# A change to a kernel

A Trainium2 kernel in raw Bass for eight cores. Each change is traced through the code before it is run; then its result is given, and at the end why.

## The inputs

From the reference program:

~~~python
kernel_name = 'mk_xattn_seq_d2_seqx_r4_b6f3cc'
~~~

The reference program's inputs, by name, type and shape, before any split over the cores:

~~~text
x: float32 [8, 512, 256]
ctx_1024: float32 [8, 1601, 256]
mask_SxS_fc0: float32 [512, 512]
L0_xattn_wq: float32 [256, 256]
L0_xattn_wk: float32 [256, 256]
L0_xattn_wv: float32 [256, 256]
L0_xattn_wo: float32 [256, 256]
L0_xattn_bo: float32 [256]
L0_xattn_gq: float32 [256]
L0_xattn_gkv: float32 [256]
L1_xattn_attn_ln_w: float32 [256]
L1_xattn_attn_ln_b: float32 [256]
L1_xattn_q_w: float32 [256, 256]
L1_xattn_q_b: float32 [256]
L1_xattn_k_w: float32 [256, 256]
L1_xattn_v_w: float32 [256, 256]
L1_xattn_v_b: float32 [256]
L1_xattn_o_w: float32 [256, 256]
L1_xattn_o_b: float32 [256]
L1_xattn_cross_ln_w: float32 [256]
L1_xattn_cross_ln_b: float32 [256]
L1_xattn_cq_w: float32 [256, 256]
L1_xattn_cq_b: float32 [256]
L1_xattn_ck_w: float32 [256, 256]
L1_xattn_cv_w: float32 [256, 256]
L1_xattn_cv_b: float32 [256]
L1_xattn_co_w: float32 [256, 256]
L1_xattn_co_b: float32 [256]
L1_xattn_mlp_ln_w: float32 [256]
L1_xattn_mlp_ln_b: float32 [256]
L1_xattn_fc1_w: float32 [1024, 256]
L1_xattn_fc1_b: float32 [1024]
L1_xattn_fc2_w: float32 [256, 1024]
L1_xattn_fc2_b: float32 [256]
~~~

## The kernel

This version passes the check below. Parts that the changes do not touch are left out, as marked.

~~~python
from contextlib import ExitStack
import concourse.bass as bass
import concourse.mybir as mybir
CORES = 8
P = 128
S, D = 512, 256
H, DH = 16, 16
KV = 1601
F = 1024
NHALF = 2
HQ = S // NHALF
HT = HQ // P
GH = 8
NG = H // GH
GW = GH * DH
VH = DH + 1
DC = D // P
FC = F // P
NQT = S // P
KVT = -(-KV // P)
SCALE = DH ** -0.5
EPS_RMS, EPS_LN = 1e-6, 1e-5
NPAR = 2
PW = P // NPAR
PB = GH // 2 // NPAR
NB = H // NPAR
CK_PARTS = [0, 0, 1]
CQ_PARTS = [0, 1, 0]
# ... lines 29 to 34 left out
K_PARTS = [0, 0, 0, 1, 1, 2]
Q_PARTS = [0, 1, 2, 0, 1, 0]
# ... lines 37 to 39 left out
PH = 4
NPASS = GH // PH
ST = 2
MAX_ROWS = PH * HT
HB = 512 // HQ
# ... lines 45 to 47 left out
NP = 2
# ... lines 49 to 72 left out
class Signal:
    def __init__(self, sem, unit=1):
        self.sem, self.unit, self.value = sem, unit, 0
    def next(self, times=1):
        self.value += self.unit * times
        return self.sem, self.value
class Use:
    def __init__(self, bank, reader, full, read, before):
        self.bank, self.reader, self.full, self.read, self.before = bank, reader, full, read, before
class Ring:
    def __init__(self, first, full, read):
        self.first, self.full, self.read = first, full, read
        self.count, self.last = 0, [None] * len(full)
# ... lines 86 to 89 left out
        self.last[i] = one.read
# ... lines 91 to 99 left out
        self.steps = -(-self.KT // ST)
L0, SELF, CROSS = Stage("L0", 0, KV, False), Stage("self", 1, S, True), Stage("cross", 2, KV, False)
# ... lines 102 to 110 left out
        self.st, self.half, self.first = STAGES[n // (NHALF * NG)], n // NG % NHALF, n % NG == 0
# ... lines 112 to 114 left out
        self.slot = n % NSLOT
UNITS = [Unit(n) for n in range(len(STAGES) * NHALF * NG)]
class Pass:
    def __init__(self, n):
        self.n, self.unit, self.part = n, UNITS[n // NPASS], n % NPASS
        self.st, self.half = self.unit.st, self.unit.half
# ... lines 121 to 124 left out
    def head(self, j):
        return self.part * PH + j
    def tiles(self, i):
        return range(i * ST, min(i * ST + ST, self.st.KT))
PASSES = [Pass(n) for n in range(len(UNITS) * NPASS)]
# ... lines 130 to 138 stand in the diff
    def __init__(self, step=None, fills=(), smalls=()):
        self.step, self.prev = step, None
        self.maxima, self.max_end, self.max_late = [], None, False
        self.mids, self.smalls, self.fills = [], list(smalls), list(fills)
        self.gelu, self.loads, self.hats = None, [], []
        self.act_loads = False
        self.times = 1
        self.norm_x, self.bias, self.start_x, self.bounds = False, False, False, False
    def jobs(self):
        return self.mids + self.smalls + self.fills
# ... lines 149 to 152 left out
def timeline():
    slots, at = [], {}
    def gap(*fills, smalls=()):
        slots.append(Slot(None, fills, smalls))
        return slots[-1]
    def steps(some):
# ... lines 159 to 162 left out
    def near(u, k):
        n = UNITS[u].st.steps
        return at[u * NPASS + k // n, k % n]
    def maxima(one, some):
        some = [x if isinstance(x, tuple) else (x, 1) for x in some]
        total, n, done, taken = sum(x for _, x in some), len(one.maxima), 0, 0
        for slot, weight in some:
# ... lines 170 to 178 left out
    def key(o, i):
# ... lines 180 to 190 left out
    key(1, 0).norm_x = True
# ... lines 192 to 200 left out
    gap(smalls=[Job("max", of=PASSES[0])]).loads += [("row", 0), ("row", 1), ("late", 0, 8)]
# ... lines 202 to 218 left out
    def lead(n):
        steps = PASSES[n].st.steps
# ... lines 221 to 228 left out
    for t, kind in ((0, "oT"), (2, "out"), (4, "hT"), (6, "k"), (8, "q")):
# ... lines 230 to 236 left out
    gap(cross_keys[3], smalls=[Job("sums", unit=UNITS[3])])
    gap(cross_keys[4], smalls=[Job("oT", L0, 1)])
    gap(*cross_keys[5:8], smalls=[Job("out", L0, 1)])
    gap(smalls=[Job("hT", L0, 1)])
    gap(smalls=[Job("k", L0, 1)])
    gap(smalls=[Job("q", L0, 1)]).loads += [("keys", SELF, 0, 0), ("self_ones",)]
# ... lines 243 to 245 left out
    gap(smalls=[Job("max", of=PASSES[8])])
# ... lines 247 to 265 left out
    near(7, 2).max_late = True
    for slot in slots[-7:]:
        slot.times = 1 if slot.fills else 2
    gap(smalls=[Job("max", of=PASSES[16])])
# ... lines 270 to 276 left out
    for u in (8, 9, 10):
        near(u + 1, 1).smalls.insert(0, Job("sums", unit=UNITS[u]))
    for t, job in ((3, Job("sums", unit=UNITS[7])), (5, Job("oT", SELF, 1)), (7, Job("out", SELF, 1)), (10, Job("hT", SELF, 1)),
                   (12, Job("q", SELF, 1))):
        near(8, t).smalls.append(job)
    near(9, 1).loads += [("queries", 10), ("queries", 11)]
    near(11, 0).smalls.append(Job("oT", CROSS, 0))
# ... lines 284 to 292 stand in the diff
    gap(Job("fc2", CROSS, 0, t=0))
    gap(Job("fc2", CROSS, 0, t=1), smalls=[Job("hT", CROSS, 1)])
    gap(*[Job("fc1", CROSS, 1, m=m) for m in range(0, FC, 2)])
    for i in range(HT):
        gap(Job("fc2", CROSS, 1, t=i))
    gap()
    for before, slot in zip(slots, slots[1:]):
        slot.prev = before.step
    return slots
def build(nc, a, out):
    ctx = ExitStack()
    with ctx:
        def sb(name, shape, dt=F32):
            return ctx.enter_context(nc.sbuf_tensor(name, shape, dt))
        def sem(name):
            return ctx.enter_context(nc.semaphore(name))
        def signal(name, unit=1):
            return Signal(sem(name), unit)
        def signals(name, n, unit=1):
# ... lines 312 to 332 left out
        x_cur = sb("x_cur", [P, NHALF, HT, D])
        x_res = sb("x_res", [P, NHALF, HT, D])
        x_hat = sb("x_hat", [P, HT, D])
        hT = sb("hT", [P, NHALF, DC, HQ])
# ... lines 337 to 347 left out
        q_bias = sb("q_bias", [P, DC])
        cross_bias = sb("cross_bias", [P, DC])
# ... lines 350 to 358 left out
        bound = sb("bound", [P, 2, 2 * DC])
# ... lines 360 to 362 left out
        total = sb("total", [P, 2])
        query_up = sb("query_up", [P, 2])
        score_scale = sb("score_scale", [P, 2])
        query_scale = sb("query_scale", [P, 2, DC])
        NTT = KVT + NQT
        neg_half = sb("neg_half", [P, NTT])
        stats = sb("stats", [P, NTT, 6])
        mean_var = sb("mean_var", [P, NTT, 2])
        spread = sb("spread", [P, 2, NTT])
# ... lines 372 to 377 stand in the diff
        neg_max = sb("neg_max", [P, MAX_ROWS])
        max_parts = sb("max_parts", [P, NPART * MAX_ROWS], BF16)
        max_rows = sb("max_rows", [NPART * MAX_ROWS, P], BF16)
        neg_parts = sb("neg_parts", [P, 2 * MAX_ROWS], F16)
        neg_rows = sb("neg_rows", [2 * MAX_ROWS, P], F16)
        recip = sb("recip", [P, HT, GH])
# ... lines 384 to 401 left out
        SC = {L0: 0, CROSS: 1}
        fc1 = mask_q.rearrange("p t k -> p (t k)").rearrange("p (c f) -> p c f", c=DC)
        fc2 = mask_k.rearrange("p t q -> p (t q)").rearrange("p (c d) -> p c d", c=FC)
# ... lines 405 to 409 left out
        psum = ctx.enter_context(nc.psum_tensor("psum", [P, 8, 512], F32))
# ... lines 411 to 414 left out
        small_ring = s_ring
        slots = timeline()
        masked, pool_masked, late_exp = signal("mask_added"), signal("mask_added_pool"), signal("masked_exp_done")
        pv_done = signal("weighted_sums_added")
# ... lines 419 to 424 stand in the diff
        stored_alone = [signals(f"tail_part_stored{i}_", NPART, 16) for i in range(NTP)]
        ring_size = {"c": NCP, "t": NTP, "x": NXP}
        hi_made = signal("first_part_made")
        bound_step, power_made, scale_step = signal("bound_step"), signal("power_made"), signal("scale_step")
        biased = signal("values_biased")
        hat_made, t_rstd_made, res_made = signal("tail_hat_made"), signal("tail_rstd_made"), signal("residual_made")
# ... lines 431 to 434 left out
        pv_at, done_at, max_at, ready_at, o_at, jobs = {}, {}, {}, {}, {}, {}
        ring_use, ring_last = {"c": 0, "t": 0, "x": 0}, {}
        slot_of, steps = {}, []
        for slot in slots:
# ... lines 439 to 455 left out
            for job in slot.jobs():
# ... lines 457 to 460 left out
                if job.split:
# ... lines 462 to 464 left out
                    if job.ring == "t":
                        job.proj = t_proj[:, i]
                        job.parts = (t_pairs if job.two else t_parts)[:, i]
                    else:
                        job.parts = (c_parts if job.ring == "c" else x_parts)[:, i]
                    job.ring_before = ring_last.get((job.ring, i))
                    if job.two:
                        job.hi_at, job.parts_at = hi_made.next(), parts_made.next()
# ... lines 473 to 481 stand in the diff
                    job.width = job.chunk[1] if job.kind == "key" else 512
                if job.kind in ("bound", "total"):
                    job.bound_at, job.power_at = bound_step.next(), power_made.next()
                if job.kind == "value" and job.st is CROSS or job.kind == "v":
                    job.biased_at = biased.next()
# ... lines 487 to 493 left out
        def the(kind, st, half=None):
            return jobs[kind, st, half][0]
        def sums_job(n):
            return [job for job in jobs["sums", None, None] if job.unit.n == n][0]
        def halves(st, half):
            n = st.index * NHALF + half - 1
            return (STAGES[n // NHALF], n % NHALF) if n >= 0 else None
        order = [("L0", 0), ("L0", 1)]
        for slot in slots:
# ... lines 503 to 518 left out
        bias_made, cross_biased = sem("query_bias_made"), sem("cross_bias_made")
# ... lines 520 to 522 left out
        queries_scaled = {st: sem(f"queries_scaled_{st.name}") for st in (L0, CROSS)}
        neg_hi_made = signal("neg_first_part_made")
        xn_made = sem("xn_made")
        self_ones, cross_ones = sem("ones_set_self"), [sem(f"ones_set_cross{g}") for g in range(NG)]
        y_stored = sem("y_stored")
# ... lines 528 to 533 stand in the diff
            eng.sem_inc(waited[name], 1)
        tile_src = [(c_tok[0:L0.rows[t], t, :], L0.rows[t]) for t in range(KVT)]
        tile_src += [(x_res[:, t // HT, t % HT, :], P) for t in range(NQT)]
        x_tiles = [[KVT + h * HT + t for t in range(HT)] for h in range(NHALF)]
        pieces = [x_tiles[0]] + T_GROUPS + [x_tiles[1]]
# ... lines 539 to 541 left out
        rstd_at = [rstd_made.next() for _ in pieces]
        hat_at = [piece_hat.next() for _ in pieces]
        early = [("w", "L0_xattn_wk"), ("w", "L0_xattn_wq"), ("col", "L0_xattn_gkv"), ("col", "L0_xattn_gq"), ("w", "L0_xattn_wv"),
                 ("row", "L0_xattn_gq"), ("row", "L0_xattn_bo")]
        first_loaded = {one: sem(f"loaded_{one[0]}_{one[1]}") for one in early}
# ... lines 547 to 560 left out
        def cut(slot, i, n=4):
            some = slot.maxima
            if slot.max_late:
                return some if i == n - 1 else []
            return some[-(-len(some) * i // n):-(-len(some) * (i + 1) // n)]
        def bank(use):
            return psum[:, use.bank]
# ... lines 568 to 570 left out
        with nc.Block() as block:
            @block.sync
            def _(sp):
# ... lines 574 to 580 left out
                def load_piece(i):
                    ts = pieces[i]
                    if i in PX:
                        h = PX.index(i)
                        sp.dma_start(x_res[:, h], a["x"][h * HQ:(h + 1) * HQ, :].rearrange("(t p) d -> p t d", p=P)).then_inc(piece_loaded[i], 16)
# ... lines 586 to 589 left out
                def load_keys(st, g, piece, some=range(len(K_PARTS))):
# ... lines 591 to 602 left out
                    for n, i in enumerate(some):
                        part = K_PARTS[i] if st is SELF else CK_PARTS[i % len(CK_PARTS)]
# ... lines 605 to 608 left out
                        if st is SELF:
                            h0 = g * GH + piece * PH
                            src = k_dram[st.index][part, h0 * DH:(h0 + PH) * DH, :].rearrange("(h d) t -> d h t", d=DH)
                            dst = keys_self[i * DH:(i + 1) * DH, h0:h0 + PH, :]
                        else:
# ... lines 614 to 616 left out
                            dst = keys(st)[row0:row0 + DH, g * GH // NPAR:(g + 1) * GH // NPAR, k0:k1]
# ... lines 618 to 631 left out
                def load_queries(unit):
# ... lines 633 to 636 left out
                    if unit.st is SELF:
                        for i in Q_ORDER:
                            part = Q_PARTS[i]
# ... lines 640 to 645 left out
                    for r in CQ_ORDER:
                        part = CQ_PARTS[r]
# ... lines 648 to 654 left out
                def store_parts(job):
                    if job.alone:
                        for part, made in enumerate(job.made_at):
                            sp.wait_ge(*made)
                            settle(sp, "sp")
                            if job.kind == "k":
                                dst = k_dram[SELF.index][part, :, job.half * HQ:(job.half + 1) * HQ].rearrange("(o p) t -> p o t", o=NG)
                            else:
                                dst = q_dram[job.st.index + 1][job.half][:, part]
# ... lines 664 to 668 left out
                    if job.kind == "key":
                        o, (c0, cw) = job.o, job.chunk
                        dst = k_dram[job.st.index][:, o * P:(o + 1) * P, c0:c0 + cw].rearrange("a p t -> p a t")
                        sp.dma_start(dst, job.parts[:, :, 0:cw]).then_inc(job.stored_at[0][0], 16)
                    else:
                        dst = q_dram[L0.index][job.half].rearrange("p a g t -> p (a g t)")
                        sp.dma_start(dst, job.parts.rearrange("p a t -> p (a t)")).then_inc(job.stored_at[0][0], 16)
                def load_max_rows(job):
                    unit, part = job.of.unit, job.of.part
                    sp.wait_ge(*job.use.read)
                    if unit.st is not SELF:
                        n = 2 * PB * HT
                        for e in range(NPAR):
                            d = queries_h[e * PW + KP:e * PW + KM, unit.slot, part * PB:(part + 1) * PB, :]
                            dst = bass.AP(tensor=d.tensor, offset=d.offset, ap=[list(d.ap[0]), [P, PB * HT], [1, P]])
# ... lines 684 to 686 left out
                    dst = bass.AP(tensor=d.tensor, offset=d.offset, ap=[list(d.ap[0]), [P, MAX_ROWS], [1, P]])
# ... lines 688 to 742 left out
            def _(pool):
# ... lines 744 to 802 left out
                    nc.gpsimd.tensor_tensor(x_res[:, h], x_cur[:, h], out_b["L0"].unsqueeze(1).broadcast_to([P, HT, D]),
                                            ALU.add).then_inc(res_made.sem, 1)
                def add_mask(slot, c):
                    one, i = slot.step
                    pool.wait_ge(*slot.uses[c].read)
                    dst = probs[:, slot.n % NP, c * 512:(c + 1) * 512].rearrange("p (j q) -> p j q", j=HB)
# ... lines 809 to 818 left out
                for slot in slots:
# ... lines 820 to 839 left out
                    for job in slot.fills:
                        if job.kind == "query0" and job.half:
                            start_x(job.half)
                        if job.kind == "v":
                            pool.wait_ge(*job.use.read)
                            for t in range(HT):
                                dst = values_self[:, :, job.half * HT + t, :, 0:DH]
                                last = nc.gpsimd.tensor_tensor(dst, dst, by_head(row["L1_xattn_v_b"]), ALU.add)
                            last.then_inc(biased.sem, 1)
                        if job.kind == "value" and job.st is CROSS:
                            pool.wait_ge(*job.use.read)
                            for i, t in enumerate(job.ts):
                                r = CROSS.rows[t]
                                dst = values_ctx[0:r, :, t, :, 0:DH]
                                last = nc.gpsimd.tensor_tensor(dst, dst, by_head(row["L1_xattn_cv_b"][0:r]), ALU.add)
                            last.then_inc(biased.sem, 1)
                    if slot.step and slot.step[0].n == 3 and slot.step[1] == 2:
# ... lines 857 to 859 left out
                        pool.wait_ge(*jobs["value", L0, None][-1].use.full)
# ... lines 861 to 873 left out
            def _(dve):
# ... lines 875 to 877 left out
                def start_norm(i):
# ... lines 879 to 892 left out
                    dve.wait_ge(*step_at[i][1])
                    nc.vector.tensor_tensor(spread[:, 0, t0:t1], mean_var[:, t0:t1, 0], mean_var[:, t0:t1, 0], ALU.mult).then_inc(norm_step.sem, 1)
                    dve.wait_ge(*step_at[i][2])
                    nc.vector.scalar_tensor_tensor(out=spread[:, 1, t0:t1], in0=spread[:, 0, t0:t1], scalar=EPS_RMS, in1=mean_var[:, t0:t1, 1],
# ... lines 897 to 902 stand in the diff
                            dve.wait_ge(*job.hi_at)
                            nc.vector.tensor_tensor(f, bank(job.use)[:, 0:cw], p[:, 0, :], ALU.subtract).then_inc(rest_step.sem, 1)
# ... lines 905 to 911 stand in the diff
                        dve.wait_ge(*job.second_at)
                        nc.vector.tensor_tensor(p[:, 2, :], f, p[:, 1, :], ALU.subtract).then_inc(parts_made.sem, 1)
                        return
                    dve.wait_ge(*job.hi_at)
                    if job.kind == "q":
                        nc.vector.tensor_tensor(job.parts[:, 1, :], job.proj, job.parts[:, 0, :], ALU.subtract).then_inc(parts_made.sem, 1)
                        return
                    b, s = bank(job.use), SC[job.st]
                    if job.kind == "key":
                        nc.vector.scalar_tensor_tensor(out=job.parts[:, 1, 0:cw], in0=b[:, 0:cw], scalar=key_scale[:, s, job.o:job.o + 1],
                                                       in1=job.parts[:, 0, 0:cw], op0=ALU.mult, op1=ALU.subtract).then_inc(parts_made.sem, 1)
# ... lines 923 to 928 left out
                    dve.wait_ge(*job.parts_at)
                    dve.sem_inc(job.use.read[0], 1)
                def power_of_two(ap):
                    i = ap.bitcast(I32)
                    nc.vector.tensor_scalar(i, i, POWER_OF_TWO, None, ALU.bitwise_and).then_inc(scale_step.sem, 1)
                    dve.wait_ge(*scale_step.next())
                def take_bound(job):
                    use, b, s = job.use, bank(job.use), SC[job.st]
                    dve.wait_ge(*use.full)
                    out_k, out_q = bound[:, s, 0:DC], bound[:, s, DC:2 * DC]
                    k_unit = D / K_BOUND ** 2
                    if job.st is L0:
                        nc.vector.tensor_scalar(out_q, b[:, DC:2 * DC], D * SCALE ** 2, None, ALU.mult).then_inc(scale_step.sem, 1)
                        dve.wait_ge(*scale_step.next())
                        nc.vector.tensor_scalar(out_k, b[:, 0:DC], k_unit, TINY, ALU.mult, ALU.add).then_inc(use.read[0], 1)
                    else:
                        nc.vector.tensor_scalar(token_max[:, 1:2], b[:, 2 * DC:2 * DC + 1], k_unit, None, ALU.mult).then_inc(scale_step.sem, 1)
                        dve.wait_ge(*scale_step.next())
                        nc.vector.tensor_scalar(out_k, b[:, 0:DC], token_max[:, 1:2], TINY, ALU.mult, ALU.add).then_inc(use.read[0], 1)
                    dve.wait_ge(*use.read)
                    dve.sem_inc(bound_step.sem, 1)
                def take_query_bound(job):
                    use, b, s = job.use, bank(job.use), SC[job.st]
                    dve.wait_ge(*use.full)
                    dve.wait_ge(vec_made, 6)
                    nc.vector.tensor_scalar(bias_sq[:, 1, :], bias_sq[:, 0, :], 2 * SCALE ** 2, None, ALU.mult).then_inc(scale_step.sem, 1)
                    dve.wait_ge(*scale_step.next())
                    nc.vector.scalar_tensor_tensor(out=bound[:, s, DC:2 * DC], in0=b[:, DC:2 * DC], scalar=4 * D * SCALE ** 2, in1=bias_sq[:, 1, :],
                                                   op0=ALU.mult, op1=ALU.add).then_inc(use.read[0], 1)
# ... lines 958 to 983 left out
                def take_maxima(some, steps):
                    for item in some:
                        use, st, half = item.use, item.of.st, item.of.half
                        c0, cw = st.chunks[item.chunk]
                        dve.wait_ge(*use.full)
                        dst = part_max[:, item.of.n % 2, item.col:item.col + 1]
                        if st.masked:
                            if item is first_self.maxima[0]:
                                dve.wait_ge(masks_loaded, 32)
                            settle(dve, "dve")
                            m = mask_q[:, half * HT + item.qt, c0:c0 + cw]
                            op = nc.vector.tensor_tensor_reduce(junk[:, use.bank - SB, 0:cw], bank(use)[:, 0:cw], m, 1.0, LOWEST, ALU.add, ALU.max, dst)
                        else:
                            op = nc.vector.tensor_reduce(dst, bank(use)[:, 0:cw], AX.X, ALU.max)
                        op.then_inc(use.read[0], 1)
                        if steps:
                            split_maxima(*steps.pop(0))
                def split_maxima(one, step):
# ... lines 1002 to 1010 left out
                    if one.st is not SELF:
                        neg = neg_max[:, :].rearrange("p (a x) -> p a x", a=NPAR)
                        hi, lo = [neg_parts[:, :].rearrange("p (a r x) -> p r a x", a=NPAR, r=2)[:, i] for i in range(2)]
                        if step == 1:
                            dve.wait_ge(*max_step.next())
                            nc.vector.tensor_scalar(hi, neg, 1.0 / MAX_UNIT, None, ALU.mult).then_inc(neg_hi_made.sem, 1)
                        if step == 2:
                            dve.wait_ge(*neg_hi_made.next())
# ... lines 1019 to 1021 left out
                    if step == 1:
                        dve.wait_ge(*max_step.next())
                        nc.vector.tensor_copy(max_parts[:, 0:n], neg_max[:, :]).then_inc(max_first.sem, 1)
                    if step == 2:
                        dve.wait_ge(*max_first.next())
                        nc.vector.tensor_tensor(neg_max[:, :], neg_max[:, :], max_parts[:, 0:n], ALU.subtract).then_inc(max_rest.sem, 1)
                    if step == 3:
                        dve.wait_ge(*max_rest.next())
                        nc.vector.tensor_copy(max_parts[:, n:2 * n], neg_max[:, :]).then_inc(max_second.sem, 1)
                    if step == 4:
                        dve.wait_ge(*max_second.next())
                        nc.vector.tensor_tensor(max_parts[:, 2 * n:3 * n], neg_max[:, :], max_parts[:, n:2 * n], ALU.subtract).then_inc(max_ready.sem, 1)
                def add_mask(slot, c):
                    one, i = slot.step
                    use = slot.uses[c]
                    dve.wait_ge(*use.full)
                    dst = bank(use).rearrange("p (j q) -> p j q", j=HB)
                    m = mask_k[:, one.tiles(i)[c // TB], one.half * HQ:(one.half + 1) * HQ]
# ... lines 1040 to 1046 stand in the diff
                        return
                    if job.kind in ("bound", "total"):
                        if job.st is CROSS:
                            (take_bound if job.kind == "bound" else take_total)(job)
                        return
                    if job.reader == "dve":
                        dve.wait_ge(*use.full)
# ... lines 1054 to 1060 left out
                    if job.kind == "sums":
# ... lines 1062 to 1064 left out
                        dve.wait_ge(*recip_made.next())
                        before = halves(unit.st, unit.half)
                        if before and unit.first:
                            dve.wait_ge(*the("oT", *before).use.full)
                        dst = o_tok[:, :, unit.g * GW:(unit.g + 1) * GW].rearrange("p t (j d) -> p t j d", j=GH)
                        nc.vector.tensor_tensor(dst, v[:, :, :, 0:DH], recip[:, :, :].unsqueeze(3).broadcast_to([P, HT, GH, DH]),
                                                ALU.mult).then_inc(use.read[0], 1)
                    if job.kind == "out":
                        dve.wait_ge(*res_at[job.st.name, job.half])
                        x = x_cur[:, job.half]
                        nc.vector.tensor_tensor(x, b.rearrange("p (t d) -> p t d", t=HT), x_res[:, job.half], ALU.add).then_inc(use.read[0], 1)
# ... lines 1076 to 1080 left out
                    if job.kind == "fc2":
                        dve.wait_ge(*res_at["mlp", job.half])
                        nc.vector.tensor_tensor(x_cur[:, job.half, job.t], b[:, 0:D], x_res[:, job.half, job.t], ALU.add).then_inc(use.read[0], 1)
                def tail_norm(job, step):
                    if step == 0:
                        dve.wait_ge(*job.use.read)
                        settle(dve, "dve")
                        for t in range(HT):
                            last = nc.vector.bn_stats(t_stats[:, t, :], x_cur[:, job.half, t, :])
                        last.then_inc(t_step.sem, 1)
                    if step == 1:
                        dve.wait_ge(*job.norm_at[0])
                        settle(dve, "dve")
                        for t in range(HT):
                            last = nc.vector.bn_aggr(t_mean_var[:, t, :], t_stats[:, t, :])
                        last.then_inc(t_step.sem, 1)
                    if step == 2:
                        dve.wait_ge(*job.norm_at[1])
                        nc.vector.tensor_scalar(t_spread[:, :], t_mean_var[:, :, 1], EPS_LN, None, ALU.add).then_inc(t_step.sem, 1)
                    if step == 3:
# ... lines 1101 to 1106 stand in the diff
                    for t in range(HT):
                        last = nc.vector.tensor_scalar(x_hat[:, t, :], x_cur[:, job.half, t, :], t_mean_var[:, t, 0:1], t_rstd[:, t:t + 1],
                                                       ALU.subtract, ALU.mult)
                    last.then_inc(hat_made.sem, 1)
# ... lines 1111 to 1128 left out
                deferred, split, norm, norms = [], None, None, [job for slot in slots for job in slot.jobs() if job.kind == "out"]
                for slot in slots:
                    if slot.norm_x:
                        start_norm(PX[1])
                    if slot.bias:
                        dve.wait_ge(w_late, 16 * n_late)
# ... lines 1135 to 1141 stand in the diff
                    while steps and not slot.maxima:
                        split_maxima(*steps.pop(0))
                    take_maxima(cut(slot, 0), steps)
                    for job in deferred:
                        rest(job)
                    for c in adds:
                        add_mask(slot, c)
# ... lines 1149 to 1163 stand in the diff
                            split_maxima(split, k)
                        split = None
                    for job in slot.late():
                        if job.reader == "dve":
                            small(job)
                        if job.kind == "out":
                            norm = job
                    deferred = slot.late()
            @block.scalar
            def _(act):
# ... lines 1174 to 1177 left out
                def exps(slot, slot_before, held):
                    one, i = slot.step
                    n = slot.n
                    if n >= NP:
                        act.wait_ge(*pv_at[steps[n - NP]])
# ... lines 1183 to 1186 left out
                    def exp(c):
                        use = slot.uses[c]
                        act.wait_ge(*slot.masked.get(c, use.full))
                        if one.st is SELF:
                            nc.scalar.activation(weights_of(c), bank(use)[0:rows_of(c)], ACT.Exp).then_inc(use.read[0], 1)
                        else:
                            r = rows_of(c)
                            nc.scalar.activation(weights_of(c), bank(use)[0:r], ACT.Exp,
                                                 scale=score_scale[0:r, SC[one.st]:SC[one.st] + 1]).then_inc(use.read[0], 1)
                    def copy(c):
                        use = slot.uses[c]
                        act.wait_ge(*use.full)
                        nc.scalar.activation(weights_of(c), bank(use)[0:rows_of(c)], ACT.Copy).then_inc(use.read[0], 1)
                    def mids():
                        for job in slot.mids:
                            work(job)
                    if slot.pooled:
# ... lines 1204 to 1208 left out
                        mids()
                        copy(b)
                        exp(2)
                        masked_exp(slot, a)
                    else:
# ... lines 1214 to 1228 stand in the diff
                    if job.kind == "xturn":
                        act.wait_ge(first_loaded["col", "L0_xattn_gq"], 16)
                        for c in range(DC):
                            last = nc.scalar.activation(hT[:, job.half, c, :], b[:, c * HQ:(c + 1) * HQ], ACT.Copy, scale=col["L0_xattn_gq"][:, c:c + 1])
                        last.then_inc(use.read[0], 1)
                    if job.kind == "turn":
                        act.wait_ge(first_loaded["col", "L0_xattn_gkv"], 16)
                        t0, t1 = job.ts[0] * P, min(job.ts[-1] * P + P, KV)
                        nc.scalar.activation(c_norm[:, job.c, t0:t1], b[:, 0:t1 - t0], ACT.Copy,
                                             scale=col["L0_xattn_gkv"][:, job.c:job.c + 1]).then_inc(use.read[0], 1)
                    if job.split:
                        if job.ring == "x" and job.ring_before is None:
                            act.wait_ge(mask_step, 2 * NPART * NQT)
                        if job.ring_before:
                            for at_ in job.ring_before:
                                act.wait_ge(*at_)
                        cw = job.width
# ... lines 1246 to 1266 stand in the diff
                            if job is jobs["key", job.st, None][0]:
                                act.wait_ge(keys_scaled[job.st], 1)
                            nc.scalar.activation(job.parts[:, 0, 0:cw], b[:, 0:cw], ACT.Copy,
                                                 scale=key_scale[:, SC[job.st], job.o:job.o + 1]).then_inc(hi_made.sem, 1)
                        else:
                            act.wait_ge(queries_scaled[L0], 1)
                            for o in range(DC):
                                last = nc.scalar.activation(job.parts[:, 0, o * HQ:(o + 1) * HQ], b[:, o * HQ:(o + 1) * HQ], ACT.Copy,
                                                            scale=query_scale[:, SC[L0], o:o + 1])
                            last.then_inc(hi_made.sem, 1)
# ... lines 1277 to 1287 left out
                    if job.kind == "oT":
                        before = halves(job.st, job.half)
                        if before:
                            act.wait_ge(*the("out", *before).use.full)
                        nc.scalar.activation(oT[:, :, :].rearrange("p c t -> p (c t)"), b, ACT.Copy).then_inc(use.read[0], 1)
                    if job.kind == "hT":
                        if job.st is L0:
                            act.wait_ge(*the("query0", L0, job.half).use.full)
                        else:
                            act.wait_ge(*the("q", STAGES[job.st.index - 1], job.half).use.full)
                        if job.st is SELF:
                            act.wait_ge(*the("v", L0, job.half).use.full)
                        for c in range(DC):
                            last = nc.scalar.activation(hT[:, job.half, c, :], b[:, c * HQ:(c + 1) * HQ], ACT.Identity,
                                                        bias=ln_b[job.st][:, c:c + 1], scale=ln_w[job.st][:, c:c + 1])
                        last.then_inc(use.read[0], 1)
                    if job.kind == "fc1":
                        for i in range(2):
# ... lines 1306 to 1311 stand in the diff
                    for t in pieces[i]:
                        src, r = tile_src[t]
                        last = nc.scalar.activation(src, src, ACT.Copy, scale=rstd[0:r, t:t + 1])
# ... lines 1315 to 1322 stand in the diff
                        exps(slot, last_masked, held)
                        held = []
# ... lines 1325 to 1331 stand in the diff
                            held.append(job)
                        else:
                            work(job)
                    if slot.act_loads:
                        for part in range(NPASS):
                            for i, k in enumerate(K_PARTS):
                                for h in range(NHALF):
                                    act.wait_ge(*the("k", L0, h).stored_at[k])
# ... lines 1340 to 1343 left out
                                nc.scalar.dma_start(keys_self[i * DH:(i + 1) * DH, h0:h0 + PH, :], src).then_inc(self_key_at[NG - 1, part][0], 16)
                    if slot.gelu is not None:
                        n = FC // 2
                        act.wait_ge(*jobs["fc1_early", CROSS, 0][(slot.gelu + 1) * n // 2 - 1].use.read)
# ... lines 1348 to 1350 left out
            def _(pe):
                loaded = set()
                pe.wait_ge(ident_made, 6)
                def pair_scores(slot, k):
# ... lines 1355 to 1362 left out
                    for b in range(HB):
                        j = one.part * PB + b
                        for e, use in enumerate(uses):
# ... lines 1366 to 1369 left out
                            if b == HB - 1:
                                mm.then_inc(use.full[0], 1)
# ... lines 1372 to 1417 left out
                def weighted_sums(one, i, which=range(ST)):
                    unit, st, of, part = one.unit, one.st, slot_of[one.n, i], one.part
# ... lines 1420 to 1632 left out
~~~

## The check

Each version is built for the chip and then run in the instruction-level simulator with its race detector on. The run must end, and the outputs must be finite and agree with the reference within bounds. A version can fail by a data race, a semaphore race, a deadlock, NaN or inf, wrong values, a read of memory that it has not written, or a refusal by the build. The simulator fills memory that was never written with NaN and refuses most reads of bytes that still belong to an earlier tile.

## Change 1, to the kernel above

~~~diff
--- before.py
+++ after.py
@@ -130,9 +130,10 @@
 class Job:
     def __init__(self, kind, st=None, half=None, **more):
         self.kind, self.st, self.half, self.more = kind, st, half, more
+        self.by_act = kind == "out" and st is SELF and half == 0
         self.split = kind in ("key", "query0", "q", "k")
         self.two = kind in ("key", "query0") or kind == "q" and st is SELF
-        self.reader = "dve" if kind in ("sums", "out", "max", "fc1_early", "fc2", "key", "query0", "query_bound", "bound", "total", "k") else "act"
+        self.reader = "dve" if kind in ("sums", "out", "max", "fc1_early", "fc2", "key", "query0", "query_bound", "bound", "total", "k", "q") else "act"
     def __getattr__(self, name):
         return self.more[name]
 class Slot:
@@ -284,9 +285,9 @@
     near(11, 2).smalls.append(Job("out", CROSS, 0))
     near(11, 4).smalls.append(Job("hT", CROSS, 0))
     early = [Job("fc1_early", CROSS, 0, m=m) for m in range(0, FC, 2)]
-    for i in (0, 1, 2):
-        near(11, (6, 8, 11)[i]).smalls.append(early[i])
-    gap().gelu = 0
+    for i in (0, 1):
+        near(11, 5 + i).smalls.append(early[i])
+    gap(early[2]).gelu = 0
     gap(early[3], smalls=[Job("sums", unit=UNITS[11])])
     gap(smalls=[Job("oT", CROSS, 1)]).gelu = 1
     gap(smalls=[Job("out", CROSS, 1)])
@@ -372,6 +373,7 @@
         rstd = sb("rstd", [P, NTT])
         t_spread = sb("t_spread", [P, HT])
         t_rstd = sb("t_rstd", [P, HT])
+        t_shift = sb("t_shift", [P, HT])
         t_stats = sb("t_stats", [P, HT, 6])
         t_mean_var = sb("t_mean_var", [P, HT, 2])
         part_max = sb("part_max", [P, 2, MAX_ROWS * L0.NCH])
@@ -419,6 +421,7 @@
         o_moved = signal("sums_moved")
         max_ready = signal("max_parts_ready")
         rest_step = signal("projection_rest")
+        proj_made = signal("query_projection_made")
         rest_made, parts_made = signal("second_part_made"), signal("last_part_made")
         stored = {"c": signals("first_parts_stored", NCP, 16), "t": signals("tail_parts_stored", NTP, 16),
                   "x": signals("cross_parts_stored", NXP, 16)}
@@ -473,9 +476,10 @@
                         job.made_at = [job.hi_at, job.parts_at]
                     else:
                         job.rest_at, job.second_at, job.parts_at = rest_step.next(), rest_made.next(), parts_made.next()
-                        if job.kind == "k":
-                            job.hi_at = hi_made.next()
-                        job.made_at = [job.hi_at if job.kind == "k" else job.use.read, job.second_at, job.parts_at]
+                        job.hi_at = hi_made.next()
+                        job.made_at = [job.hi_at, job.second_at, job.parts_at]
+                    if job.kind == "q":
+                        job.proj_at = proj_made.next()
                     job.alone = job.kind in ("k", "q")
                     job.stored_at = [one.next() for one in stored_alone[i][0:len(job.made_at)]] if job.alone else [stored[job.ring][i].next()]
                     ring_last[job.ring, i] = job.stored_at
@@ -528,6 +532,7 @@
         max_step, max_first = signal("max_negated"), signal("max_first_part")
         max_rest, max_second = signal("max_rest"), signal("max_second_part")
         recip_made = signal("reciprocals_made")
+        shift_made = sem("tail_shift_made")
         gelu_done = sem("early_gelu_done")
         waited = {"dve": sem("vector_waited"), "sp": sem("sync_waited"), "act": sem("scalar_waited")}
         def settle(eng, name):
@@ -897,6 +902,21 @@
                                                    op0=ALU.add, op1=ALU.add).then_inc(norm_step.sem, 1)
                 def last_parts(job):
                     cw = job.width
+                    if job.kind == "q":
+                        if job is the("q", L0, 0):
+                            dve.wait_ge(bias_made, 1)
+                        if job is the("q", SELF, 0):
+                            dve.wait_ge(cross_biased, 1)
+                        dve.wait_ge(*job.hi_at)
+                        for at_ in job.ring_before or ():
+                            dve.wait_ge(*at_)
+                        for o in range(DC):
+                            c = slice(o * HQ, (o + 1) * HQ)
+                            by, to = (SCALE, q_bias) if job.st is L0 else (query_scale[:, SC[CROSS], o:o + 1], cross_bias)
+                            last = nc.vector.tensor_scalar(job.proj[:, c], bank(job.use)[:, c], by, to[:, o:o + 1], ALU.mult, ALU.add)
+                        last.then_inc(proj_made.sem, 1)
+                        dve.wait_ge(*job.proj_at)
+                        dve.sem_inc(job.use.read[0], 1)
                     if not job.two:
                         f, p = job.proj[:, 0:cw], job.parts[:, :, 0:cw]
                         if job.kind == "k":
@@ -905,7 +925,6 @@
                             dve.wait_ge(*job.rest_at)
                             dve.sem_inc(job.use.read[0], 1)
                         else:
-                            dve.wait_ge(*job.use.read)
                             nc.vector.tensor_tensor(f, f, p[:, 0, :], ALU.subtract).then_inc(rest_step.sem, 1)
                             dve.wait_ge(*job.rest_at)
                         nc.vector.tensor_copy(p[:, 1, :], f).then_inc(rest_made.sem, 1)
@@ -1040,7 +1059,7 @@
                     nc.vector.tensor_tensor(dst, dst, m.unsqueeze(1).broadcast_to([P, HB, HQ]), ALU.add).then_inc(masked.sem, 1)
                 def small(job):
                     use, b = job.use, bank(job.use)
-                    if job.kind in ("key", "query0", "k"):
+                    if job.kind in ("key", "query0", "k", "q"):
                         return
                     if job.kind == "query_bound":
                         take_query_bound(job)
@@ -1101,6 +1120,10 @@
                         tail_hat(job)
                 def tail_hat(job):
                     dve.wait_ge(*job.rstd_at)
+                    if job.by_act:
+                        nc.vector.scalar_tensor_tensor(out=t_shift[:, :], in0=t_mean_var[:, :, 0], scalar=-1.0, in1=t_rstd[:, :],
+                                                       op0=ALU.mult, op1=ALU.mult).then_inc(shift_made, 1)
+                        return
                     before = halves(job.st, job.half)
                     if before:
                         dve.wait_ge(*the("hT", *before).use.full)
@@ -1135,7 +1158,7 @@
                         nc.vector.tensor_scalar(q_bias[:, :], col["L1_xattn_q_b"], SCALE, None, ALU.mult).then_inc(bias_made, 1)
                     adds = list(slot.masked) if slot.step else []
                     steps = [(split, k) for k in range(5 if split.st is SELF else 3)] if split else []
-                    steps += [(norm, k) for k in range(4)] if norm else []
+                    steps += [(norm, k) for k in (0, 1, 2, None, 3)] if norm else []
                     norm = None
                     if steps:
                         split_maxima(*steps.pop(0))
@@ -1149,15 +1172,18 @@
                     take_maxima(cut(slot, 1), steps)
                     for job in slot.mids:
                         small(job)
-                    for i in (2, 3):
-                        take_maxima(cut(slot, i), steps)
+                        if job.kind == "out":
+                            for k in range(3):
+                                tail_norm(job, k)
+                    take_maxima(cut(slot, 2), steps)
+                    for job in slot.mids:
+                        if job.kind == "out":
+                            tail_norm(job, 3)
+                    take_maxima(cut(slot, 3), steps)
                     for one, step in steps:
                         split_maxima(one, step)
                     for job in slot.mids:
                         rest(job)
-                        if job.kind == "out":
-                            for k in range(4):
-                                tail_norm(job, k)
                     split = slot.max_end
                     if split and (split.st is SELF or not slot.step):
                         for k in range(5 if split.st is SELF else 3):
@@ -1214,15 +1240,19 @@
                         for c in range(len(slot.uses)):
                             exp(c)
                             if c == 1:
+                                if ends_unit(slot):
+                                    move_sums(slot.prev[0].unit)
                                 for job in held:
                                     work(job)
+                def ends_unit(slot):
+                    return slot.prev and slot.prev[0].part == NPASS - 1 and slot.prev[1] == slot.prev[0].st.steps - 1
                 def move_sums(unit):
                     act.wait_ge(*done_at[unit.n])
                     if unit.n:
                         act.wait_ge(*sums_job(unit.n - 1).use.full)
                     nc.scalar.activation(o_sum[:, :], o_ps[:, :], ACT.Copy).then_inc(o_moved.sem, 1)
                 def work(job):
-                    if job.reader != "act" and job.kind not in ("key", "query0", "k"):
+                    if job.reader != "act" and job.kind not in ("key", "query0", "k", "q"):
                         return
                     use, b = job.use, bank(job.use)
                     act.wait_ge(*use.full)
@@ -1246,21 +1276,17 @@
                         if job.kind == "q" and job.st is L0:
                             if job is the("q", L0, 0):
                                 act.wait_ge(bias_made, 1)
-                            for dst in (job.proj, job.parts[:, 0]):
-                                for o in range(DC):
-                                    last = nc.scalar.activation(dst[:, o * HQ:(o + 1) * HQ], b[:, o * HQ:(o + 1) * HQ], ACT.Identity,
-                                                                bias=q_bias[:, o:o + 1], scale=SCALE)
-                            last.then_inc(use.read[0], 1)
+                            for o in range(DC):
+                                last = nc.scalar.activation(job.parts[:, 0, o * HQ:(o + 1) * HQ], b[:, o * HQ:(o + 1) * HQ], ACT.Identity,
+                                                            bias=q_bias[:, o:o + 1], scale=SCALE)
+                            last.then_inc(hi_made.sem, 1)
                         elif job.kind == "q":
                             if job is the("q", SELF, 0):
                                 act.wait_ge(cross_biased, 1)
-                            for dst in (job.proj, job.parts[:, 0]):
-                                for o in range(DC):
-                                    last = nc.scalar.activation(dst[:, o * HQ:(o + 1) * HQ], b[:, o * HQ:(o + 1) * HQ], ACT.Identity,
-                                                                bias=cross_bias[:, o:o + 1], scale=query_scale[:, SC[CROSS], o:o + 1])
-                            last.then_inc(use.read[0], 1)
-                            act.wait_ge(*use.read)
-                            act.sem_inc(hi_made.sem, 1)
+                            for o in range(DC):
+                                last = nc.scalar.activation(job.parts[:, 0, o * HQ:(o + 1) * HQ], b[:, o * HQ:(o + 1) * HQ], ACT.Identity,
+                                                            bias=cross_bias[:, o:o + 1], scale=query_scale[:, SC[CROSS], o:o + 1])
+                            last.then_inc(hi_made.sem, 1)
                         elif job.kind == "k":
                             nc.scalar.activation(job.parts[:, 0, 0:cw], b[:, 0:cw], ACT.Copy).then_inc(hi_made.sem, 1)
                         elif job.kind == "key":
@@ -1306,6 +1332,14 @@
                             last = nc.scalar.activation(h1[:, job.half, job.m + i, :], b[:, i * HQ:(i + 1) * HQ], ACT.Gelu,
                                                         bias=fc1_b[:, job.m + i:job.m + i + 1])
                         last.then_inc(use.read[0], 1)
+                def tail_hat(job):
+                    act.wait_ge(*job.rstd_at)
+                    act.wait_ge(shift_made, 1)
+                    act.wait_ge(*the("hT", *halves(job.st, job.half)).use.full)
+                    for t in range(HT):
+                        last = nc.scalar.activation(x_hat[:, t, :], x_cur[:, job.half, t, :], ACT.Identity, bias=t_shift[:, t:t + 1],
+                                                    scale=t_rstd[:, t:t + 1])
+                    last.then_inc(hat_made.sem, 1)
                 def start_hat(i):
                     act.wait_ge(*rstd_at[i])
                     settle(act, "act")
@@ -1315,8 +1349,11 @@
                     last.then_inc(piece_hat.sem, 1)
                 for one, n in ((early[2], "L0_xattn_gkv"), (early[3], "L0_xattn_gq")):
                     nc.scalar.dma_start(col[n], a[n + "_col"]).then_inc(first_loaded[one], 16)
-                last_masked, held = None, []
+                last_masked, held, hats = None, [], []
                 for slot in slots:
+                    for job in hats:
+                        tail_hat(job)
+                    hats = [job for job in slot.jobs() if job.by_act]
                     for i in slot.hats:
                         start_hat(i)
                     if slot.step:
@@ -1325,7 +1362,7 @@
                     elif last_masked:
                         masked_exp(last_masked, POOL_MASKED[1])
                     last_masked = slot if slot.step and slot.pooled else None
-                    if slot.prev and slot.prev[0].part == NPASS - 1 and slot.prev[1] == slot.prev[0].st.steps - 1:
+                    if ends_unit(slot) and (not slot.step or slot.step[0].st is SELF):
                         move_sums(slot.prev[0].unit)
                     for job in slot.late():
                         if slot.step and job.kind == "key":
~~~

### Trace

1. Hunks in the diff's order.
- `Job`: adds `by_act` (only `out`, SELF, half 0); moves `q` to reader "dve".
- `timeline`: early fc1 jobs 0 and 1 go to `near(11, 5)` and `near(11, 6)`; job 2 becomes a gap fill with `gelu = 0`.
- Buffers: `t_shift` [128, 2] fp32, 8 bytes a partition.
- Semaphores: `proj_made`, `shift_made`.
- Job values: every `q` takes a `hi_made` value and a `proj_at`; the first `made_at` of a non-two `q` becomes `hi_at`.
- `last_parts`: DVE computes `job.proj` from PSUM and increments `use.read`; a `use.read` wait goes.
- `small`, `work`: `q` joins the kind lists.
- DVE `tail_hat`: for `by_act`, writes `t_shift` and returns.
- Norm steps: `(0, 1, 2, None, 3)`; in mids, steps 0-2 follow `small`, step 3 follows cut 2.
- Act: `move_sums` moves after exp 1 for non-SELF step slots; `q` writes only part 0; new `tail_hat`; list `hats`.

2. The `q` bank. Does anything still increment `use.read` twice, or not at all? Act formerly ended with `last.then_inc(use.read[0], 1)`; both branches now end with `last.then_inc(hi_made.sem, 1)`. DVE issues `dve.wait_ge(*job.proj_at)` and then `dve.sem_inc(job.use.read[0], 1)`. For SELF the two-part path returns at `parts_made` before the closing `sem_inc`; for L0 the not-two path returns, and its other `sem_inc` belongs to the `k` branch. One increment each. `work` lets `q` past its reader test, and `small` returns on `q` before its generic `use.full` path.

3. PSUM access by two engines. Act reads the bank, then DVE reads the same bank. The Trainium skill's PSUM page says reads by two engines on one bank and quadrant collide. Here DVE first executes `dve.wait_ge(*job.hi_at)`, and that increment sits on the last of DC = 2 ACTIVATEs on a strict FIFO engine. The next PE write follows `use.read`, which follows `proj_at`. Ordered on both sides.

4. Values of `hi_made`. Previously the two-part jobs and `k` took values; now L0 `q` also takes one through the unconditional `job.hi_at = hi_made.next()`, and act supplies the matching increment in the L0 branch. SELF `q` trades a wait and `sem_inc` for a `then_inc`, still one. The semaphore stays with one engine, and count equals use. `made_at` has three entries for L0 (`hi_at`, `second_at`, `parts_at`) and two for SELF, matching the parts stored.

5. Reuse of `job.proj`. Its last reader is DVE's subtraction for the previous job in ring slot i, whose `parts_made` precedes that job's store. DVE waits on every `ring_before`, so the rewrite is ordered. The removed `use.read` wait before `f - p[:, 0]` is replaced by `hi_at` for part 0 and `proj_at` for `f`. For SELF, `parts[:, 1] = proj - parts[:, 0]` has both waits too.

6. Operands of the new `tensor_scalar`. The slices are 0:256 and 256:512 of one 512-wide bank; output is SBUF. For L0 the scalars are an immediate and `q_bias[:, o:o + 1]`; for SELF two [128, 1] fp32 pointers, of one dtype as needed. `bias_made` covers `q_bias`; `cross_biased`, the wait act uses for the same pair, covers `cross_bias` and `query_scale`. Act and DVE may round differently, but the residue is taken from `proj` itself, so the parts still sum to `proj` within their precision.

7. Can DVE's `rest(q)` and act wait on each other? DVE already waited on act's completion for `q` at this same point, through `use.read` or `hi_at`. The new act increment comes no later. The added dependence is PE on DVE for the bank, the arrangement `k` has in the printed code. No new cycle is visible.

8. Early fc1. `hT` for CROSS 0 is a small of `near(11, 4)`. Job 0 is a small of slot 5, behind that slot's scores, so it does not hold those exps back. Gelu 0 waits on index (0 + 1) * 4 // 2 - 1 = 1, the job at `near(11, 6)`, before the gap. Job 2 has m = 4 and writes h1 columns 4 and 5, while gelu 0 handles the first half. Gelu 1 waits on index 3, in the following gap. Job order 0, 1, 2, 3 is kept.

9. Norm steps. A `None` step matches none of `step == 0` to `3` in `tail_norm`; the dispatcher at the head of `split_maxima` is left out. Steps 0, 1, 2 and 3 still run in order, so `t_step` values agree. Mids wait in step 0 on `job.use.read`, incremented just before by `small`. Step 3 now waits for the pool's `rstd` before cut 3; the pool's line is left out. What is printed of pool shows no dependence on cut 3.

10. `t_shift`. It is -mean * rstd, and act computes rstd * x + shift, which equals (x - mean) * rstd. `t_mean_var` was awaited through `norm_at[1]`, `t_rstd` through `rstd_at`. Only one job has `by_act`, so `shift_made` reaches 1 once. Act waits on both `rstd_at` and `shift_made`; x_cur, written by DVE, precedes `shift_made` through step 0's wait.

11. `x_hat` and `hat_made`. `halves(SELF, 0)` gives n = 1, hence (L0, 1), so act waits for that transpose before overwriting. Could act's and DVE's increments of `hat_made` be confused? DVE made values 1 and 2, consumed by the PE `hT` jobs; act makes 3 after `hT` (L0, 1) is full; DVE makes 4 only after `hT` (SELF, 0), which consumes 3. The chain orders all four. The next writer of `t_rstd` lies behind `out` (SELF, 1), later on PE than that `hT`.

12. Act waits at the start of the slot after `out`. If `out` is a mid, DVE writes `t_shift` inside the earlier slot, after cut 2, and needs nothing act does in the next slot. If it were a late small, DVE would do step 3 in the same slot in which act waits first, and maxima could depend on act's exps. The lines placing `out`, SELF, 0 are left out. The mids branch for `out`, with step 3 placed inside the slot, fits the first reading; no printed line shows the second.

13. `move_sums`. Non-SELF slots run it once, inside the else branch at c == 1; with four uses c == 1 is reached. Gaps and SELF keep the outer call. A SELF slot that is not pooled would run it twice; the assignment of `slot.pooled` is left out, and the pooled branch with its pool masks is SELF's. `done_at` needs the previous slot's weighted sums, whose exps were already issued. PE would have to demand exp 2 or 3, or held work, before those sums for a cycle; PE's loop is left out. Act holds only `key` jobs, and no printed line puts one at the last slot of a non-SELF unit, so held work there is likely absent.

14. Weighing. Counts, orders and operands that are printed close. The riskiest new access is act's read of `t_shift`, `t_rstd` and `x_cur` in `tail_hat`, closed by `act.wait_ge(shift_made, 1)`. Remaining risk is a deadlock through the earlier `move_sums` or the slot-start wait, neither shown by a printed line. The forecast is a pass.

Verdict before the run: it passes the check (chance of passing: 72 in 100).

### Result

The version passed the check. It also gave the right result on a Trainium2 chip.

## Why change 1 passed

A near version failed with a data race:

~~~text
PsumBankConflict: PSUM bank conflict (core 0): DVE READ(psum) and the earlier Activation READ(psum) both use PSUM bank 3, partitions 0-31, and nothing orders them: the earlier instruction is Activation instruction #254 and engine DVE is only synchronized with Activation instructions through #250.
Prior Instruction I-3332 : ACT Activation wait:S[query_bias_made]>=1 out=[dt.bfloat16@t_parts_set+1536:[[3072, 128], [1, 256]]] in=[dt.float32@psum_set+1536:[[4096, 128], [1, 256]], dt.float32@q_bias_set:[[2, 128], [1, 1]], 0.25, 0] func=ActivationFunctionType.Identity 
[cut]
~~~

From that version to this one:

~~~diff
--- before.py
+++ after.py
@@ -908,5 +908,5 @@
                         if job is the("q", SELF, 0):
                             dve.wait_ge(cross_biased, 1)
-                        dve.wait_ge(*job.use.full)
+                        dve.wait_ge(*job.hi_at)
                         for at_ in job.ring_before or ():
                             dve.wait_ge(*at_)
@@ -917,5 +917,4 @@
                         last.then_inc(proj_made.sem, 1)
                         dve.wait_ge(*job.proj_at)
-                        dve.wait_ge(*job.hi_at)
                         dve.sem_inc(job.use.read[0], 1)
                     if not job.two:
~~~

The change makes two engines read one PSUM bank for each `q` job. Activation reads it to write `job.parts[:, 0]`, and DVE reads it again through `bank(job.use)[:, c]` to write `job.proj`. Before the change only Activation read it there.

The Trainium skill's PSUM page states the deciding rule: two engines on one bank and quadrant at once collide, reads against reads included. The line that keeps them apart is `dve.wait_ge(*job.hi_at)`, placed before DVE's loop. Its increment, `last.then_inc(hi_made.sem, 1)`, rides on the last of Activation's two ACTIVATEs, so it fires on completion, and that engine's queue is strict FIFO.

The near version had `dve.wait_ge(*job.use.full)` in that place instead. That wait shows only that PE has filled the bank; Activation waits for the same event, so both engines could read together. It did wait on `hi_at`, but after the DVE reads. The message shows this: DVE READ against Activation READ on bank 3, with Activation instruction #254 unordered and DVE synchronized only through #250. The printed prior instruction, with scale 0.25 and `q_bias`, is the L0 `q` ACTIVATE.

Afterwards `dve.wait_ge(*job.proj_at)` precedes `dve.sem_inc(job.use.read[0], 1)`, so the bank is released only after both engines have read it.

The trace in hindsight. The forecast was right. Step 3 decided it: it named the read-against-read collision and closed it with `dve.wait_ge(*job.hi_at)`, the line the near version lacked at that place. Step 14 ranked `t_shift` as the riskiest access instead; the near run shows the `q` bank to be a break one wait away. 

Steps 9, 12 and 13 rested on left-out lines: the step dispatcher, the placement of `out` for SELF half 0, `slot.pooled`, and PE's loop. The pass shows that the earlier `move_sums` and the wait at the slot start make no deadlock in this build. The chip run gave the right result, which the simulator alone would not settle.

To carry over. When a change gives a PSUM bank and quadrant a second reading engine, check that one of the two engines' reads is ordered after the other's completion; a wait on the bank being full orders only the writer.
